# A change to a kernel

A Trainium2 kernel in Tile for eight cores. Each change is traced through the code before it is run; then its result is given, and at the end why.

## The inputs

From the reference program:

~~~python
kernel_name = 'mk_adj_preln_d2_adj_r2_7d0e90'
~~~

The reference program's inputs, by name, type and shape, before any split over the cores:

~~~text
x: bfloat16 [16, 512, 128]
adj: bfloat16 [512, 512]
L0_gnn_alpha_train: bfloat16 [512]
L0_gnn_w: bfloat16 [128, 128]
L0_gnn_d: bfloat16 [128]
L0_gnn_fc_in_w: bfloat16 [128, 128]
L0_gnn_fc_in_b: bfloat16 [128]
L1_gnn_Wc: bfloat16 [128, 128]
L1_gnn_bc: bfloat16 [128]
L1_gnn_g1: bfloat16 [128]
L1_gnn_be1: bfloat16 [128]
L1_gnn_Wq: bfloat16 [128, 128]
L1_gnn_Wk: bfloat16 [128, 128]
L1_gnn_Wv: bfloat16 [128, 128]
L1_gnn_Wo: bfloat16 [128, 128]
L1_gnn_bo: bfloat16 [128]
L1_gnn_g2: bfloat16 [128]
L1_gnn_be2: bfloat16 [128]
L1_gnn_W1: bfloat16 [128, 256]
L1_gnn_b1: bfloat16 [256]
L1_gnn_W2: bfloat16 [256, 128]
L1_gnn_b2: bfloat16 [128]
L1_gnn_g3: bfloat16 [128]
L1_gnn_be3: bfloat16 [128]
~~~

## The kernel

This version passes the check below.

~~~python
import contextlib
from math import comb
import concourse.bass as bass
from concourse import mybir
from concourse.replica_groups import get_cc_xor_peer_info
BF = mybir.dt.bfloat16
F = mybir.dt.float32
ALU = mybir.AluOpType
ACTF = mybir.ActivationFunctionType
AX = mybir.AxisListType
DT = 0.125
EPS = 1e-5
NEG = -30000.0
N_EIG = 6
def input_shard_spec():
    return {"x": (("core_a", "core_b", "hbm"), None, None)}
def kernel(tc, ins, outs):
    nc = tc.nc
    I = {k.replace("L0_gnn_", "a_").replace("L1_gnn_", ""): v for k, v in ins.items()}
    x_d, adj_d, out = I["x"], I["adj"], outs[0]
    V, S, G, P, SP = nc.vector, nc.scalar, nc.gpsimd, nc.tensor, nc.sync
    with (
        tc.sbuf_pool(name="cst", bufs=1) as cst,
        tc.sbuf_pool(name="wk", bufs=2) as wk,
        tc.psum_pool(name="ps", bufs=2) as ps,
        tc.psum_pool(name="pacc", bufs=1) as pacc,
        contextlib.ExitStack() as phase,
    ):
        phase.enter_context(tc.block(schedule_with_timeline_sim=True))
        def T(shape, dt=BF, name=None):
            return cst.tile(shape, dt, name=name)
        def W(shape, dt=BF, name=None, bufs=2):
            return wk.tile(shape, dt, name=name, bufs=bufs)
        def PS(shape, dt=F, tag="m"):
            return ps.tile(shape, dt, name=tag, tag=tag)
        def PX(shape, dt=F, tag="po"):
            return pacc.tile(shape, dt, name=tag, tag=tag)
        S.preload_act_table_set("natural_log_exp_and_others")
        pid = nc.partition_id()
        hi, lo2 = pid // 2, (pid % 2) * 2
        idn = T([128, 128], name="idn")
        G.memset(idn[:], 1.0)
        G.affine_select(out=idn[:], in_=idn[:], compare_op=ALU.is_equal, fill=0.0, base=0,
                        pattern=[[-1, 128]], channel_multiplier=1)
        xs = T([128, 2, 4, 128], name="xs")
        A = T([128, 4, 512], name="A")
        xv = x_d[:, :, :].rearrange("b (p t) d -> p b t d", t=4)
        av = adj_d[:, :].rearrange("(p t) m -> p t m", t=4)
        ac = T([128, 4], name="ac")
        w0 = T([128, 128], name="w0")
        colb = T([128, 10], name="colb")
        Wf = T([128, 128], name="Wf")
        def col(ap, i, n=1, eng=None):
            (eng or SP).dma_start(out=colb[:, i:i + n], in_=ap.rearrange("(k p) -> p k", p=128))
        SP.dma_start(out=A[:, 0:2], in_=av[:, 0:2])
        S.dma_start(out=A[:, 2:4], in_=av[:, 2:4])
        SP.dma_start(out=ac[:], in_=I["a_alpha_train"][:].rearrange("(p t) -> p t", t=4))
        S.dma_start(out=w0[:], in_=I["a_w"][:, :])
        col(I["a_d"][:], 0, eng=S)
        SP.dma_start(out=xs[:, 0], in_=xv[:, 0])
        SP.dma_start(out=xs[:, 1], in_=xv[:, 1])
        SP.dma_start(out=Wf[:], in_=I["a_fc_in_w"][:, :])
        col(I["a_fc_in_b"][:], 1)
        col(I["g1"][:], 2)
        col(I["be1"][:], 3)
        Wm = {}
        for n in ("Wc", "Wk", "Wq", "Wv", "Wo"):
            Wm[n] = T([128, 128], name=n)
            SP.dma_start(out=Wm[n][:], in_=I[n][:, :])
        rowt = T([128, 128], name="rowt")
        G.memset(rowt[:], 0.0)
        bro = T([128, 2, 128], name="bro")
        G.memset(bro[:], 0.0)
        col(I["g2"][:], 4)
        col(I["be2"][:], 5)
        col(I["b1"][:], 6, 2)
        SP.dma_start(out=bro[0:1, 0], in_=I["bc"][:].unsqueeze(0))
        SP.dma_start(out=bro[0:1, 1], in_=I["bo"][:].unsqueeze(0))
        SP.dma_start(out=rowt[0:1], in_=I["b2"][:].unsqueeze(0))
        SP.dma_start(out=rowt[1:2], in_=I["be2"][:].unsqueeze(0))
        W1 = T([128, 256], name="W1")
        SP.dma_start(out=W1[:], in_=I["W1"][:, :])
        W2 = T([128, 2, 128], name="W2")
        SP.dma_start(out=W2[:], in_=I["W2"][:, :].rearrange("(k p) d -> p k d", p=128))
        g3 = T([128, 128], name="g3")
        be3 = T([128, 128], name="be3")
        colf = T([128, 10], F, name="colf")
        warm = T([128, 512], name="warm")
        V.memset(warm[:], 0.0)
        nsel = T([128, 4, 128], name="nsel")
        V.memset(nsel[:], 0.0)
        ones = T([128, 128], name="ones")
        V.memset(ones[:], 1.0)
        epst = T([128, 1], F, name="epst")
        V.memset(epst[:], EPS)
        onef = T([128, 128], F, name="onef")
        V.memset(onef[:], 1.0)
        wps = PS([128, 512])
        for i in range(10):
            P.matmul(wps[:], lhsT=warm[:, 0:128], rhs=warm[:], start=True, stop=True)
        cc_ = T([128, 4], F, name="cc")
        V.tensor_scalar(cc_[:], ac[:], -1.0, 80.0, ALU.mult, ALU.min)
        S.activation(cc_[:], cc_[:], ACTF.Exp)
        V.tensor_scalar(cc_[:], cc_[:], 1.0, 2.0 / DT, ALU.add, ALU.mult)
        V.reciprocal(cc_[:], cc_[:])
        cch = T([128, 1], F, name="cch")
        V.tensor_copy(cch[:], cc_[:, bass.ds(hi, 1)])
        CIc = T([128, 128], name="CIc")
        V.tensor_scalar_mul(CIc[:], idn[:], cch[:, 0:1])
        nidn = T([128, 128], name="nidn")
        V.tensor_scalar_mul(nidn[:], idn[:], -1.0)
        V.tensor_copy(nsel[:, bass.ds(hi, 1), :], nidn[:].unsqueeze(1))
        CI = T([128, 4, 128], name="CI")
        for t in range(4):
            V.tensor_scalar_mul(CI[:, t], idn[:], cc_[:, t:t + 1])
        ccb = cc_[:].unsqueeze(2).to_broadcast([128, 4, 128])
        Av = A[:].rearrange("p t (q s) -> p t s q", s=4)
        Ah = T([128, 512], name="Ah")
        V.tensor_copy(Ah[:].unsqueeze(1), A[:, bass.ds(hi, 1), :])
        V.tensor_copy(colf[:, 0:1], colb[:, 0:1])
        dcl = T([128, 1], F, name="dcl")
        V.tensor_scalar(dcl[:], colf[:, 0:1], 0.0, 1.0, ALU.max, ALU.min)
        wp = PS([128, 128], BF)
        P.transpose(wp[:], w0[:], idn[:])
        wT = T([128, 128], name="wT")
        S.copy(wT[:], wp[:])
        wTd = T([128, 128], name="wTd")
        V.tensor_scalar(wTd[:], wT[:], dcl[:, 0:1], DT, ALU.mult, ALU.mult)
        R = T([128, 9, 128], name="R")
        G.tensor_copy(R[:, 0], idn[:])
        qp = PS([128, 128])
        P.matmul(qp[:], lhsT=wTd[:], rhs=wT[:], start=True, stop=True)
        V.scalar_tensor_tensor(R[:, 1], idn[:], 1.0 - DT, qp[:], ALU.mult, ALU.add)
        Ahv = Ah[:].rearrange("p (q s) -> p s q", s=4)
        p = PS([128, 4, 128], F, "s")
        for s in range(4):
            P.matmul(p[:, s], lhsT=Ahv[:, s], rhs=CIc[:], start=True, stop=False)
            P.matmul(p[:, s], lhsT=nsel[:, s], rhs=CIc[:], start=False, stop=True)
        for i in range(7):
            P.matmul(wps[:], lhsT=warm[:, 0:128], rhs=warm[:], start=True, stop=True)
        d_ = T([128, 4, 128], name="d1")
        V.tensor_tensor(d_[:], p[:], ccb, ALU.mult)
        P2g = T([128, 8, 2, 128], name="P2g")
        P3g = T([128, 8, 2, 128], name="P3g")
        hh = []
        for i in range(2):
            p = PS([128, 4, 128], F, "s")
            for m in range(4):
                for k in range(4):
                    P.matmul(p[:, m], lhsT=Av[:, k, m], rhs=d_[:, k], start=k == 0, stop=False)
                P.matmul(p[:, m], lhsT=nidn[:], rhs=d_[:, m], start=False, stop=True)
            h = T([128, 2, 128], name=f"Ph{i}")
            S.copy(h[:], p[:, bass.ds(lo2, 2), :])
            hh.append(h)
            if i == 0:
                d_ = T([128, 4, 128], name="d2")
                V.tensor_tensor(d_[:], p[:], ccb, ALU.mult)
        with tc.collective(replica_groups=[list(range(8))], shared_outs=[P2g[:], P3g[:]], sems=2) as cc:
            for i, (g, h) in enumerate(((P2g, hh[0]), (P3g, hh[1]))):
                cc.remote_dma_broadcast_einops(g[:].rearrange("p r s c -> p r (s c)"), h[:].rearrange("p s c -> p (s c)"),
                                               remote_sem=cc.sems[i], repeat="R p f -> S p R f")
            for i, g in enumerate((P2g, P3g)):
                cc.wait_inc(cc.sems[i], 16, acquire=[g[:]])
        def gt(g, s, n):
            return g[:, 2 * n + s // 2, s % 2]
        def gr(g, s):
            return g[:].rearrange("p (n h) s c -> p n h s c", h=2)[:, :, s // 2, s % 2]
        for a, lo, n in ((1, 1, 1), (2, 1, 2), (4, 1, 4)):
            p = PS([128, n, 128])
            P.matmul(p[:], lhsT=R[:, a], rhs=R[:, lo:lo + n], start=True, stop=True)
            V.tensor_copy(R[:, a + 1:a + 1 + n], p[:])
        AT = T([128, 4, 4, 128], name="AT")
        S2 = T([128, 4, 4, 128], name="S2")
        MB = T([128, 4, 512], name="MB")
        for s in range(4):
            p = PX([128, 4, 128], BF, "psm" if s % 2 else "po")
            for t in range(4):
                P.transpose(p[:, t], Av[:, t, s], idn[:])
            S.copy(AT[:, s], p[:])
            (V if s % 2 else G).tensor_tensor(S2[:, s], AT[:, s], Av[:, s], ALU.add)
        v = W([128, 4], name="v")
        V.memset(v[:], 1.0)
        irho = T([128, 1], F, name="irho")
        for it in range(N_EIG + 1):
            p = PX([128, 4])
            for j in range(4):
                for i in range(4):
                    P.matmul(p[:, j:j + 1], lhsT=S2[:, i, j], rhs=v[:, i:i + 1], start=i == 0, stop=i == 3)
            if it == N_EIG:
                break
            if it == 0:
                y = T([128, 4], F, name="y0")
                V.tensor_copy(y[:], p[:])
                tot = PX([128, 4])
                P.matmul(tot[:], lhsT=onef[:], rhs=y[:], start=True, stop=True)
                rt = T([128, 1], F, name="rtot")
                V.tensor_reduce(rt[:], tot[:], AX.X, ALU.add)
                V.tensor_scalar_mul(rt[:], rt[:], 1.0 / 512.0)
                V.reciprocal(irho[:], rt[:])
                p = y
            v = W([128, 4], name="v")
            V.tensor_scalar_mul(v[:], p[:], irho[:, 0:1])
        qd = T([128, 2, 4], F, name="qd")
        V.tensor_tensor(qd[:, 0], p[:], v[:], ALU.mult)
        V.tensor_tensor(qd[:, 1], v[:], v[:], ALU.mult)
        qs = T([128, 2], F, name="qs")
        V.tensor_reduce(qs[:], qd[:], AX.X, ALU.add)
        lp = PX([128, 2])
        P.matmul(lp[:], lhsT=onef[:], rhs=qs[:], start=True, stop=True)
        ld = T([128, 2], F, name="ld")
        V.tensor_copy(ld[:], lp[:])
        den = T([128, 1], F, name="den")
        V.scalar_tensor_tensor(den[:], ld[:, 1:2], 2e-8, ld[:, 0:1], ALU.mult, ALU.add)
        V.reciprocal(den[:], den[:])
        lam2 = T([128, 1], F, name="lam2")
        V.scalar_tensor_tensor(lam2[:], ld[:, 1:2], 4.0, den[:], ALU.mult, ALU.mult)
        def stats(src, mv, t0=0):
            st = W([128, 4, 6], F, name="st")
            for t in range(4):
                V.bn_stats(st[:, t], src[:, t])
            for t in range(4):
                V.bn_aggr(mv[:, t0 + t], st[:, t])
        def rstd_act(mv, n):
            ve = W([128, n], F, name=f"ve{n}")
            S.activation(ve[:], mv[:, :, 1], ACTF.Ln, bias=epst[:, 0:1])
            y = W([128, n], F, name=f"rs{n}", bufs=4)
            S.activation(y[:], ve[:], ACTF.Exp, scale=-0.5)
            return y
        def transpose4(src, tag):
            p = PS([128, 4, 128], BF, tag)
            for t in range(4):
                P.transpose(p[:, t], src[:, t], idn[:])
            return p
        mv8 = T([128, 8, 2], F, name="mv8")
        for b in range(2):
            stats(xs[:, b], mv8, 4 * b)
        rs8 = rstd_act(mv8, 8)
        nm8 = T([128, 4], F, name="nm8")
        V.scalar_tensor_tensor(nm8[:], mv8[:, 4:8, 0], -1.0, rs8[:, 4:8], ALU.mult, ALU.mult)
        x0 = []
        x0T = []
        for b in range(2):
            o = W([128, 4, 128], name="x0n")
            for t in range(4):
                j = 4 * b + t
                if b == 0:
                    V.tensor_scalar(o[:, t], xs[:, b, t], mv8[:, j, 0:1], rs8[:, j:j + 1], ALU.subtract, ALU.mult)
                else:
                    S.activation(o[:, t], xs[:, b, t], ACTF.Relu, scale=rs8[:, j:j + 1], bias=nm8[:, t:t + 1])
            if b == 0:
                V.tensor_scalar_max(o[:], o[:], 0.0)
            x0.append(o)
            tp = transpose4(o, "m")
            xt = W([128, 4, 128], name="x0T")
            (S.copy if b == 0 else V.tensor_copy)(xt[:], tp[:])
            x0T.append(xt)
        PT = T([128, 4, 4, 128], name="PT")
        for s2 in range(2):
            p = PS([128, 2, 4, 128], F, "s")
            for i in range(2):
                s = 2 * s2 + i
                for t in range(4):
                    P.matmul(p[:, i, t], lhsT=Av[:, t, s], rhs=CI[:, t], start=True, stop=t != s)
                    if t == s:
                        P.matmul(p[:, i, t], lhsT=nidn[:], rhs=CI[:, t], start=False, stop=True)
            S.copy(PT[:, 2 * s2:2 * s2 + 2], p[:])
        sid = {}
        for c in (1, 7, 6, 5, 15, 4, 10, 20, 3, 35, 2, 21):
            sid[c] = T([128, 128], name=f"sid{c}")
            V.tensor_scalar_mul(sid[c][:], idn[:], DT * c)
        sWf = {1: Wf}
        for c in (8, 28, 56, 70):
            sWf[c] = T([128, 128], name=f"sWf{c}")
            V.tensor_scalar_mul(sWf[c][:], Wf[:], float(c))
        Gm = T([128, 9, 128], name="Gm")
        for grp in ((6, 7, 8), (3, 4, 5), (0, 1, 2)):
            p = PS([128, 3, 128])
            for i, j in enumerate(grp):
                P.matmul(p[:, i], lhsT=sWf[comb(8, j)][:], rhs=R[:, 8 - j], start=True, stop=j > 7)
                for k in range(0, 8 - j):
                    P.matmul(p[:, i], lhsT=sid[comb(j + k, j)][:], rhs=R[:, k], start=False, stop=k == 7 - j)
            S.copy(Gm[:, grp[0]:grp[0] + 3], p[:])
        UT = T([128, 4, 128], name="UT")
        Bm = T([128, 128], name="Bm")
        def bias_chain():
            V.tensor_copy(colf[:, 1:2], colb[:, 1:2])
            U = T([128, 4, 9], name="U")
            V.memset(U[:, :, 0], 1.0)
            for j in range(2):
                p = PX([128, 4], F, "psm")
                for n in range(4):
                    for m in range(4):
                        P.matmul(p[:, n:n + 1], lhsT=PT[:, m, n], rhs=U[:, m, j:j + 1], start=m == 0, stop=m == 3)
                V.tensor_copy(U[:, :, j + 1], p[:])
            for j in range(2):
                p = PX([128, 4, 3], F, "psm")
                for n in range(4):
                    for m in range(4):
                        P.matmul(p[:, n], lhsT=gt(P3g, m, n), rhs=U[:, m, 3 * j:3 * j + 3], start=m == 0, stop=m == 3)
                V.tensor_copy(U[:, :, 3 * j + 3:3 * j + 6], p[:])
            G.memset(UT[:], 0.0)
            p = PX([9, 4, 128], BF, "psm")
            for n in range(4):
                P.transpose(p[:, n], U[:, n], idn[:])
            V.tensor_copy(UT[0:9], p[:])
            bz = T([128, 9, 9], name="bz")
            G.memset(bz[:], 0.0)
            for j in range(9):
                G.tensor_scalar_mul(bz[:, j, j:j + 1], colf[:, 1:2], float(comb(8, j)))
            G.memset(Bm[:], 0.0)
            p = PX([9, 128], F, "psm")
            for j in range(9):
                P.matmul(p[:], lhsT=bz[:, j], rhs=R[:, 8 - j], start=j == 0, stop=j == 8)
            V.tensor_copy(Bm[0:9], p[:])
        r = [None, None]
        xr = [None, None]
        VT = [[x0T[b]] for b in range(2)]
        TAG = ("s", "m")
        def baby(b, src, nm):
            p = PS([128, 4, 128], F, TAG[b])
            for s in range(4):
                P.matmul(p[:], lhsT=x0[b][:, s], rhs=src(s), start=s == 0, stop=s == 3)
            t_ = W([128, 4, 128], name=nm)
            S.copy(t_[:], p[:])
            VT[b].append(t_)
        def stage(b, i):
            p = PS([128, 4, 128], F, TAG[b])
            for t in range(4):
                for k in range(3):
                    P.matmul(p[:, t], lhsT=VT[b][k][:, t], rhs=Gm[:, 3 * i + k], start=k == 0, stop=i == 2 and k == 2)
                if i == 0:
                    P.matmul(p[:, t], lhsT=UT[:, t], rhs=Bm[:], start=False, stop=False)
                    P.matmul(p[:, t], lhsT=idn[:], rhs=xs[:, b, t], start=False, stop=False)
                if i < 2:
                    for s in range(4):
                        P.matmul(p[:, t], lhsT=gt(P3g, s, t), rhs=r[b][:, s], start=False, stop=s == 3)
            if i > 0:
                r[b] = W([128, 4, 128], name=f"r{b}")
                (V.tensor_copy if b else S.copy)(r[b][:], p[:])
            else:
                xr[b] = p
        def l0(b):
            baby(b, lambda s: PT[:, s], "V1T")
            baby(b, lambda s: gr(P2g, s), "V2T")
            stage(b, 2)
            if b == 0:
                bias_chain()
            stage(b, 1)
            stage(b, 0)
        V.tensor_copy(colf[:, 2:8], colb[:, 2:8])
        SP.dma_start(out=g3[:], in_=I["g3"][:].partition_broadcast(128))
        SP.dma_start(out=be3[:], in_=I["be3"][:].partition_broadcast(128))
        Cm = T([128, 128], name="Cm")
        V.tensor_scalar_add(Cm[:], idn[:], -1.0 / 128.0)
        onesD = T([128, 128], name="onesD")
        G.memset(onesD[:], 1.0 / 128.0)
        blk = T([128, 128], name="blk")
        G.memset(blk[:], 0.0)
        for h in range(4):
            G.memset(blk[32 * h:32 * h + 32, 32 * h:32 * h + 32], 1.0)
        zer = T([128, 128], name="zer")
        G.memset(zer[:], 0.0)
        idf = T([128, 128], F, name="idf")
        G.tensor_copy(idf[:], idn[:])
        self_ = T([128, 4, 128], F, name="self")
        G.memset(self_[:], 0.0)
        for h in range(4):
            G.memset(self_[32 * h:32 * h + 1, h], 1.0)
        pw = T([128, 1], F, name="pw")
        G.memset(pw[:], -0.5)
        eps3 = T([128, 1], F, name="eps3")
        V.memset(eps3[:], EPS)
        tiny = T([128, 1], F, name="tiny")
        V.memset(tiny[:], 1e-37)
        def centre(w_ap, nm, k=1):
            m = T([128, k], F, name=nm + "_m")
            V.tensor_reduce(m[:], w_ap, AX.X, ALU.add)
            V.tensor_scalar_mul(m[:], m[:], 1.0 / 128.0)
            o = T([128, k, 128], name=nm + "_c")
            for i in range(k):
                V.tensor_scalar(o[:, i], w_ap[:, i], m[:, i:i + 1], None, ALU.subtract)
            return o
        Wcc = centre(Wm["Wc"][:].unsqueeze(1), "Wc")
        Woc = centre(Wm["Wo"][:].unsqueeze(1), "Wo")
        W2c = centre(W2[:], "W2", 2)
        broc = centre(bro[:], "bro", 2)
        ones4 = T([128, 512], name="ones4")
        G.memset(ones4[:], 1.0)
        r2c = centre(rowt[:].unsqueeze(1), "rw")
        rows4 = T([128, 4, 128], name="rows4")
        G.tensor_copy(rows4[:], r2c[:].to_broadcast([128, 4, 128]))
        W1g = T([128, 256], name="W1g")
        V.tensor_scalar_mul(W1g[:], W1[:], colf[:, 4:5])
        D2 = T([128, 128], name="D2")
        V.tensor_scalar_mul(D2[:], Cm[:], colf[:, 4:5])
        g3b = g3[:].unsqueeze(1)
        rowsg = T([128, 4, 128], name="rowsg")
        G.tensor_tensor(rowsg[:], rows4[:], g3b.to_broadcast([128, 4, 128]), ALU.mult)
        W2g = T([128, 2, 128], name="W2g")
        G.tensor_tensor(W2g[:], W2c[:], g3b.to_broadcast([128, 2, 128]), ALU.mult)
        D2g = T([128, 128], name="D2g")
        G.tensor_tensor(D2g[:], D2[:], g3[:], ALU.mult)
        bvec = T([128, 2], F, name="bvec")
        p = PX([128, 2], F, "psm")
        for k in range(2):
            P.matmul(p[:, k:k + 1], lhsT=W1[:, k * 128:(k + 1) * 128], rhs=colb[:, 5:6], start=True, stop=True)
        V.tensor_tensor(bvec[:], p[:], colf[:, 6:8], ALU.add)
        SCL = 1.0 / (32.0 ** 0.5)
        LIM = 80.0 / SCL
        xb3 = [None, None]
        last_exp = [None]
        fl = [None]
        def fill(n, src):
            for _ in range(n if fl[0] is not None else 0):
                P.matmul(fl[0][:], lhsT=zer[:], rhs=src, start=True, stop=True)
        def t_rstd(yT, nm, tag, after=None, act_sq=False):
            sq = W([128, 512], name="sq")
            if act_sq:
                S.activation(sq[:], yT[:], ACTF.Square)
            else:
                yb = W([128, 512], name="yb")
                V.tensor_copy(yb[:], yT[:])
                V.tensor_tensor(sq[:], yb[:], yb[:], ALU.mult)
            vp = PS([128, 512], F, tag)
            P.matmul(vp[:], lhsT=onesD[:], rhs=sq[:], start=True, stop=True)
            fill(6, sq[:])
            lg = W([128, 512], F, name="lg")
            ln = S.activation(lg[:], vp[:], ACTF.Ln, bias=eps3[:, 0:1])
            if after is not None:
                tc.add_manual_dep(ln.ins, after.ins.name, NOSYNC, reason="one table switch")
            last_exp[0] = S.activation(lg[:], lg[:], ACTF.Exp, scale=-0.5)
            o = W([128, 4, 128], name=nm)
            V.tensor_tensor(o[:].rearrange("p a b -> p (a b)"), yT[:], lg[:], ALU.mult)
            fill(3, o[:].rearrange("p a b -> p (a b)"))
            return o
        def l1_pre(b, tag):
            fl[0] = PX([128, 512]) if b == 0 else None
            mv = W([128, 4, 2], F, name="mv", bufs=4)
            stats(xr[b], mv)
            xc = W([128, 2, 128], F, name="xc")
            if b == 0:
                for t in (0, 1):
                    V.tensor_scalar(xc[:, t], xr[b][:, t], mv[:, t, 0:1], 0.0, ALU.subtract, ALU.max)
            rs = rstd_act(mv, 4)
            nm = W([128, 4], F, name="nm")
            if b == 0:
                V.scalar_tensor_tensor(nm[:], mv[:, :, 0], -1.0, rs[:], ALU.mult, ALU.mult)
            else:
                G.tensor_tensor(nm[:], mv[:, :, 0], rs[:], ALU.mult)
                G.tensor_scalar_mul(nm[:], nm[:], -1.0)
            xh = W([128, 4, 128], name="xh")
            for t in ((2, 3) if b == 0 else range(4)):
                S.activation(xh[:, t], xr[b][:, t], ACTF.Relu, scale=rs[:, t:t + 1], bias=nm[:, t:t + 1])
            if b == 0:
                for t in (0, 1):
                    V.tensor_scalar_mul(xh[:, t], xc[:, t], rs[:, t:t + 1])
            tp = transpose4(xh, tag)
            xhT = W([128, 4, 128], name="xhT")
            S.copy(xhT[:], tp[:])
            p = PS([128, 4, 128], F, tag)
            for s in range(4):
                P.matmul(p[:], lhsT=xh[:, s], rhs=AT[:, s], start=s == 0, stop=s == 3)
            xb3[b] = W([128, 4, 128], F, name="xb3")
            V.tensor_tensor(xb3[b][:], xr[b][:], be3[:].unsqueeze(1).to_broadcast([128, 4, 128]), ALU.add)
            xpT = W([128, 4, 128], name="xpT")
            V.scalar_tensor_tensor(xpT[:], p[:], lam2[:, 0:1], xhT[:], ALU.mult, ALU.subtract)
            z = PS([128, 512], F, tag)
            P.matmul(z[:], lhsT=broc[:, 0], rhs=ones4[:], start=True, stop=False)
            P.matmul(z[:], lhsT=Wcc[:, 0], rhs=xpT[:], start=False, stop=True)
            zn = t_rstd(z, "zn", tag, act_sq=True)
            x1T = W([128, 4, 128], name="x1T")
            hT = W([128, 4, 128], name="hT")
            S.activation(hT[:], zn[:], ACTF.Relu, scale=colf[:, 2:3], bias=colf[:, 3:4])
            fill(3, hT[:])
            V.tensor_tensor(x1T[:], hT[:], xhT[:], ALU.add)
            qT = W([128, 512], name="qT")
            kT = W([128, 512], name="kT")
            p = PS([128, 512], F, tag)
            P.matmul(p[:], lhsT=Wm["Wq"][:], rhs=x1T[:], start=True, stop=True)
            S.copy(qT[:], p[:])
            p = PS([128, 512], F, tag)
            P.matmul(p[:], lhsT=Wm["Wk"][:], rhs=x1T[:], start=True, stop=True)
            V.tensor_copy(kT[:], p[:])
            sqq = W([128, 2, 512], name="sqq")
            V.tensor_tensor(sqq[:, 0], qT[:], qT[:], ALU.mult)
            V.tensor_tensor(sqq[:, 1], kT[:], kT[:], ALU.mult)
            p = PS([128, 512], F, tag)
            for i in range(2):
                P.matmul(p[:], lhsT=blk[:], rhs=sqq[:, i], start=i == 0, stop=i == 1)
            fill(3, sqq[:, 1])
            mx = W([128, 1], F, name="mx")
            V.tensor_reduce(mx[:], p[:], AX.X, ALU.max)
            safe = W([128, 1], F, name="safe")
            V.tensor_single_scalar(safe[:], mx[:], LIM, ALU.is_le)
            qg = W([128, 512], name="qg")
            V.tensor_scalar_mul(qg[:], qT[:], safe[:, 0:1])
            vv = W([128, 4, 128], name="vv")
            p = PS([128, 4, 128], F, tag)
            for t in range(4):
                P.matmul(p[:, t], lhsT=x1T[:, t], rhs=Wm["Wv"][:], start=True, stop=True)
            S.copy(vv[:], p[:])
            return dict(x1T=x1T, qT=qT, kT=kT, qg=qg, vv=vv, safe=safe)
        def attn(b, c):
            qg, kT, vv = c["qg"], c["kT"], c["vv"]
            po = PX([128, 512], F, "po")
            psm = PX([128, 512], F, "psm")
            Ep = None
            for i in range(7 * b):
                P.matmul(psm[:], lhsT=zer[:], rhs=qg[:], start=i == 0, stop=False)
            for mt in range(4):
                E = W([128, 4, 512], name="E", bufs=3)
                sp = [PS([128, 2, 512], F, "s") for _ in range(2)]
                for h in range(4):
                    P.matmul(sp[h // 2][:, h % 2], lhsT=kT[32 * h:32 * h + 32, mt * 128:(mt + 1) * 128],
                             rhs=qg[32 * h:32 * h + 32, :], start=True, stop=True, tile_position=(32 * h, 0))
                if Ep is not None and mt < 3:
                    for h in range(3 if b == 0 else 1):
                        P.matmul(po[:], lhsT=zer[:], rhs=Ep[:, h], start=False, stop=False)
                Ep = E
                for hp in range(2):
                    last_exp[0] = S.activation(E[:, 2 * hp:2 * hp + 2], sp[hp][:], ACTF.Exp, scale=SCL)
                    V.tensor_tensor(E[:, 2 * hp:2 * hp + 2], E[:, 2 * hp:2 * hp + 2],
                                    MB[:, mt].unsqueeze(1).to_broadcast([128, 2, 512]), ALU.mult)
                for h in range(4):
                    P.matmul(po[32 * h:32 * h + 32, :], lhsT=vv[:, mt, 32 * h:32 * h + 32], rhs=E[:, h],
                             start=mt == 0, stop=mt == 3, tile_position=(0, 32 * h))
                for h in range(4):
                    P.matmul(psm[32 * h:32 * h + 32, :], lhsT=ones[:, 0:32], rhs=E[:, h],
                             start=mt == 0 and b == 0, stop=mt == 3, tile_position=(0, 32 * h))
            rc = W([128, 512], F, name="rc")
            S.activation(rc[:], psm[:], ACTF.Ln, bias=tiny[:, 0:1])
            last_exp[0] = S.activation(rc[:], rc[:], ACTF.Exp, scale=-1.0)
            V.tensor_tensor(c["oT"][:], po[:], rc[:], ALU.mult)
        def exact_attn(b, c):
            def masked(mask):
                mk = W([128, 512], F, name="mk")
                V.tensor_single_scalar(mk[:], mask, 0.0, ALU.is_gt)
                ng = W([128, 512], F, name="ng")
                V.tensor_scalar(ng[:], mk[:], -1.0, 1e9, ALU.add, ALU.mult)
                def one(p):
                    sm = W([128, 512], F, name="sm")
                    V.scalar_tensor_tensor(sm[:], p, SCL, mk[:], ALU.mult, ALU.mult)
                    V.tensor_tensor(sm[:], sm[:], ng[:], ALU.add)
                    return sm
                return one
            def heads(lhs, rhs, i):
                sp = [PS([128, 2, 512], F, "s") for _ in range(2)]
                for h in range(4):
                    P.matmul(sp[h // 2][:, h % 2], lhsT=lhs[32 * h:32 * h + 32, i * 128:(i + 1) * 128],
                             rhs=rhs[32 * h:32 * h + 32, :], start=True, stop=True, tile_position=(32 * h, 0))
                return [sp[h // 2][:, h % 2] for h in range(4)]
            Mx = W([128, 4, 128], F, name="Mx", bufs=1)
            V.memset(Mx[:], 0.0)
            for nt in range(4):
                mk = W([128, 4, 128], name="mkn")
                V.tensor_copy(mk[:], Av[:, nt])
                one = masked(mk[:].rearrange("p a b -> p (a b)"))
                for h, p in enumerate(heads(c["qT"], c["kT"], nt)):
                    V.tensor_reduce(Mx[:, nt, 32 * h:32 * h + 1], one(p)[:], AX.X, ALU.max)
            p = PS([128, 4, 128], F, "m")
            for nt in range(4):
                P.matmul(p[:, nt], lhsT=Mx[:, nt], rhs=idf[:], start=True, stop=True)
            RM = W([128, 512], F, name="RM", bufs=1)
            V.tensor_copy(RM[:], p[:].rearrange("p a b -> p (a b)"))
            MX = W([128, 4, 512], F, name="MX", bufs=1)
            for h in range(4):
                p = PS([128, 512], F, "m")
                P.matmul(p[:], lhsT=self_[:, h], rhs=RM[:], start=True, stop=True)
                V.tensor_copy(MX[:, h], p[:])
            po = PX([128, 512], F, "po")
            psm = PX([128, 512], F, "psm")
            for mt in range(4):
                one = masked(MB[:, mt])
                for h, p in enumerate(heads(c["kT"], c["qT"], mt)):
                    sm = one(p)
                    V.tensor_tensor(sm[:], sm[:], MX[:, h], ALU.subtract)
                    e = W([128, 512], name="ee")
                    last_exp[0] = S.activation(e[:], sm[:], ACTF.Exp)
                    for o_, l in ((po, c["vv"][:, mt, 32 * h:32 * h + 32]), (psm, ones[:, 0:32])):
                        P.matmul(o_[32 * h:32 * h + 32, :], lhsT=l, rhs=e[:], start=mt == 0, stop=mt == 3,
                                 tile_position=(0, 32 * h))
            rc = W([128, 512], F, name="rc")
            V.reciprocal(rc[:], psm[:])
            V.tensor_tensor(c["oT"][:], po[:], rc[:], ALU.mult)
        def mid(b, c, tag, after=None):
            y = PS([128, 512], F, tag)
            P.matmul(y[:], lhsT=broc[:, 1], rhs=ones4[:], start=True, stop=False)
            P.matmul(y[:], lhsT=Cm[:], rhs=c["x1T"][:], start=False, stop=False)
            P.matmul(y[:], lhsT=Woc[:, 0], rhs=c["oT"][:], start=False, stop=True)
            return t_rstd(y, "x2T", tag, after, after is None)
        def ffn(b, x2T, tag, after):
            mT = W([128, 2, 4, 128], name="mT")
            for k in range(2):
                p = PS([128, 4, 128], F, tag)
                P.matmul(p[:], lhsT=W1g[:, k * 128:(k + 1) * 128], rhs=x2T[:], start=True, stop=True)
                ge = S.activation(mT[:, k], p[:], ACTF.Gelu, bias=bvec[:, k:k + 1])
                tc.add_manual_dep(ge.ins, after.ins.name, NOSYNC, reason="one table switch")
            return mT, ge
        NOSYNC = mybir.DependencyInfo(mybir.DependencyClass.NoSync, mybir.DependencyReason.DATA)
        def table(name, after):
            t = S.preload_act_table_set(name)
            tc.add_manual_dep(t.ins, after.ins.name, NOSYNC, reason="one table switch")
            return t
        def tail(b, x2T, mT, o, tag, after=None):
            if tag == "s":
                yy = PS([128, 2, 4, 128], F, "s")
                y = [yy[:, 0, 0:2], yy[:, 1, 0:2]]
                yg = PS([128, 4, 128], F, "s")
            else:
                y = [PS([128, 2, 128], F, "m")[:] for _ in range(2)]
                yg = PX([128, 4, 128], F, "po")
            for hf in range(2):
                P.matmul(y[hf], lhsT=ones[:], rhs=rows4[:, 0:2], start=True, stop=False)
                for t in range(2):
                    P.matmul(y[hf][:, t], lhsT=x2T[:, 2 * hf + t], rhs=D2[:], start=False, stop=False)
            for k in range(2):
                for t in (2, 0, 3, 1):
                    P.matmul(y[t // 2][:, t % 2], lhsT=mT[:, k, t], rhs=W2c[:, k], start=False, stop=k == 1 and t % 2 == 1)
            P.matmul(yg[:], lhsT=ones[:], rhs=rowsg[:], start=True, stop=False)
            for t in range(4):
                P.matmul(yg[:, t], lhsT=x2T[:, t], rhs=D2g[:], start=False, stop=False)
            for t in range(4):
                for k in range(2):
                    P.matmul(yg[:, t], lhsT=mT[:, k, t], rhs=W2g[:, k], start=False, stop=k == 1 and t == 3)
            mv = W([128, 4, 2], F, name="mv", bufs=4)
            st = W([128, 2, 6], F, name="st2")
            jk = W([128, 2, 128], name="jk")
            for t in range(2):
                S.activation(jk[:, t], y[1][:, t], ACTF.Square, scale=128.0 ** -0.5, accum_out=mv[:, 2 + t, 1:2])
                V.bn_stats(st[:, t], y[0][:, t])
            for t in range(2):
                V.bn_aggr(mv[:, t], st[:, t])
            ve = W([128, 4], F, name="vet")
            rs = W([128, 4], F, name="rst")
            if after is None:
                G.tensor_scalar_add(ve[:], mv[:, :, 1], EPS)
                G.tensor_tensor(rs[:], ve[:], pw[:, 0:1].to_broadcast([128, 4]), ALU.pow)
            else:
                l = S.activation(ve[:], mv[:, :, 1], ACTF.Ln, bias=eps3[:, 0:1])
                tc.add_manual_dep(l.ins, after.ins.name, NOSYNC, reason="one table switch")
                S.activation(rs[:], ve[:], ACTF.Exp, scale=-0.5)
            for t in range(4):
                V.scalar_tensor_tensor(o[:, t], yg[:, t], rs[:, t:t + 1], xb3[b][:, t], ALU.mult, ALU.add)
        gath = [T([128, 8, 512], name=f"gath{b}") for b in range(2)]
        for b in range(2):
            G.memset(gath[b][:], 0.0)
        rmx = T([128, 4, 256], name="rmx")
        V.tensor_tensor(rmx[:], A[:, :, 0:256], A[:, :, 256:512], ALU.max)
        V.tensor_tensor(rmx[:, :, 0:128], rmx[:, :, 0:128], rmx[:, :, 128:256], ALU.max)
        V.tensor_tensor(rmx[:, :, 0:64], rmx[:, :, 0:64], rmx[:, :, 64:128], ALU.max)
        V.tensor_tensor(rmx[:, :, 0:32], rmx[:, :, 0:32], rmx[:, :, 32:64], ALU.max)
        V.tensor_tensor(rmx[:, :, 0:16], rmx[:, :, 0:16], rmx[:, :, 16:32], ALU.max)
        rm4 = T([128, 4], F, name="rm4")
        V.tensor_reduce(rm4[:], rmx[:, :, 0:16], AX.X, ALU.max)
        dmin = T([128, 1], F, name="dmin")
        V.tensor_reduce(dmin[:], rm4[:], AX.X, ALU.min)
        l0(0)
        C = [l1_pre(0, "s")]
        l0(1)
        for s in range(4):
            V.tensor_single_scalar(MB[:, s], AT[:, s].rearrange("p a b -> p (a b)"), 0.0, ALU.is_gt)
        C.append(l1_pre(1, "m"))
        ov = out[:, :, :].rearrange("(r b) (p t) d -> b p r (t d)", b=2, t=4)
        for b in range(2):
            C[b]["oT"] = W([128, 512], name="oT")
            C[b]["o"] = W([128, 4, 128], name="o")
        u = T([128, 1], F, name="u")
        V.tensor_tensor(u[:], C[0]["safe"][:], C[1]["safe"][:], ALU.mult)
        V.tensor_scalar(dmin[:], dmin[:], 0.0, None, ALU.is_gt)
        V.tensor_tensor(u[:], u[:], dmin[:], ALU.mult)
        p = PS([128, 1], F, "m")
        P.matmul(p[:], lhsT=onef[:], rhs=u[:], start=True, stop=True)
        ui = T([128, 1], mybir.dt.int32, name="ui")
        V.tensor_single_scalar(ui[:], p[:], 127.5, ALU.is_gt)
        attn(0, C[0])
        x2a = mid(0, C[0], "m")
        attn(1, C[1])
        def tail_slow(b, x2T, mT, o, after):
            y = PS([128, 4, 128], F, "m")
            P.matmul(y[:], lhsT=ones[:], rhs=rows4[:], start=True, stop=False)
            for t in range(4):
                P.matmul(y[:, t], lhsT=x2T[:, t], rhs=D2[:], start=False, stop=False)
                for k in range(2):
                    P.matmul(y[:, t], lhsT=mT[:, k, t], rhs=W2c[:, k], start=False, stop=k == 1 and t == 3)
            mv = W([128, 4, 2], F, name="mv", bufs=4)
            stats(y, mv)
            ve = W([128, 4], F, name="vet")
            l = S.activation(ve[:], mv[:, :, 1], ACTF.Ln, bias=eps3[:, 0:1])
            tc.add_manual_dep(l.ins, after.ins.name, NOSYNC, reason="one table switch")
            rs = W([128, 4], F, name="rst")
            S.activation(rs[:], ve[:], ACTF.Exp, scale=-0.5)
            fg = W([128, 4, 128], F, name="fg", bufs=1)
            for t in range(4):
                V.scalar_tensor_tensor(fg[:, t], y[:, t], rs[:, t:t + 1], g3[:], ALU.mult, ALU.mult)
            V.tensor_tensor(o[:], fg[:], xb3[b][:], ALU.add)
        gt_ = table("gelu_and_others", last_exp[0])
        m0, ge = ffn(0, x2a, "m", gt_)
        x2b = mid(1, C[1], "s", table("natural_log_exp_and_others", ge))
        m1, _ = ffn(1, x2b, "s", table("gelu_and_others", last_exp[0]))
        tail(0, x2a, m0, C[0]["o"], "m")
        ok = nc.values_load(ui[0:1, 0:1], engines=[mybir.EngineType.PE, mybir.EngineType.Activation, mybir.EngineType.DVE],
                            min_val=0, max_val=1)
        def fallback(b):
            with tc.If(ok == 0):
                exact_attn(b, C[b])
                x2 = mid(b, C[b], "m")
                m, ge = ffn(b, x2, "m", last_exp[0])
                tail_slow(b, x2, m, C[b]["o"], table("natural_log_exp_and_others", ge))
        def deliver(cc, b):
            for arm in tc.SwitchCoreId([mybir.EngineType.Pool]):
                rank = arm.logical % 8
                if rank:
                    to = get_cc_xor_peer_info(arm.logical, rank, node_id_4=arm.node_id_4)
                    cc.remote_dma(gath[b][:, rank], C[b]["o"][:].rearrange("p t d -> p (t d)"), remote_sem=cc.sems[b],
                                  pid=to.peer_pid, routing_id=to.peer_routing_id, dma_engine_mask=to.peer_dma_mask)
                else:
                    if b == 0:
                        cc.wait_entry_barrier(synchronizes=[g[:] for g in gath])
                    inc = 0
                    for r in range(1, 8):
                        fr = get_cc_xor_peer_info(arm.logical + r, r, node_id_4=arm.node_id_4)
                        inc += bin(fr.peer_dma_mask).count("1")
                    cc.wait_inc(cc.sems[b], inc, acquire=[gath[b][:]])
            SP.dma_start(out=ov[b][:, 0], in_=C[b]["o"][:].rearrange("p t d -> p (t d)"))
            SP.dma_start(out=ov[b][:, 1:8], in_=gath[b][:, 1:8])
        phase.close()
        fallback(0)
        with tc.collective(replica_groups=[list(range(8))], shared_outs=[g[:] for g in gath], sems=2) as cc:
            deliver(cc, 0)
            with tc.block(schedule_with_timeline_sim=True):
                tail(1, x2b, m1, C[1]["o"], "s", S.preload_act_table_set("natural_log_exp_and_others"))
            fallback(1)
            deliver(cc, 1)
~~~

## The check

Each version is built for the chip and then run in the instruction-level simulator with its race detector on. The run must end, and the outputs must be finite and agree with the reference within bounds. A version can fail by a data race, a semaphore race, a deadlock, NaN or inf, wrong values, a read of memory that it has not written, or a refusal by the build. The simulator fills memory that was never written with NaN and refuses most reads of bytes that still belong to an earlier tile. Tile gives a tile its slot at its first write; tiles of one tag take their slots in the order in which the code first writes them, while other ready work may be reordered; a deadlock over slots is found when the kernel is built.

## Change 1, to the kernel above

~~~diff
--- before.py
+++ after.py
@@ -393,13 +393,16 @@
         V.tensor_scalar_mul(W1g[:], W1[:], colf[:, 4:5])
         D2 = T([128, 128], name="D2")
         V.tensor_scalar_mul(D2[:], Cm[:], colf[:, 4:5])
-        g3b = g3[:].unsqueeze(1)
-        rowsg = T([128, 4, 128], name="rowsg")
-        G.tensor_tensor(rowsg[:], rows4[:], g3b.to_broadcast([128, 4, 128]), ALU.mult)
-        W2g = T([128, 2, 128], name="W2g")
-        G.tensor_tensor(W2g[:], W2c[:], g3b.to_broadcast([128, 2, 128]), ALU.mult)
-        D2g = T([128, 128], name="D2g")
-        G.tensor_tensor(D2g[:], D2[:], g3[:], ALU.mult)
+        rowsyg = T([128, 4, 128], name="rowsyg")
+        D2yg = T([128, 2, 128], name="D2yg")
+        W2yg = T([128, 2, 2, 128], name="W2yg")
+        G.tensor_copy(D2yg[:, 0], D2[:])
+        G.tensor_tensor(D2yg[:, 1], D2[:], g3[:], ALU.mult)
+        for k in range(2):
+            G.tensor_copy(rowsyg[:, 2 * k], rows4[:, 0])
+            G.tensor_tensor(rowsyg[:, 2 * k + 1], rows4[:, 0], g3[:], ALU.mult)
+            G.tensor_copy(W2yg[:, k, 0], W2c[:, k])
+            G.tensor_tensor(W2yg[:, k, 1], W2c[:, k], g3[:], ALU.mult)
         bvec = T([128, 2], F, name="bvec")
         p = PX([128, 2], F, "psm")
         for k in range(2):
@@ -544,11 +547,11 @@
                     return sm
                 return one
             def heads(lhs, rhs, i):
-                sp = [PS([128, 2, 512], F, "s") for _ in range(2)]
                 for h in range(4):
-                    P.matmul(sp[h // 2][:, h % 2], lhsT=lhs[32 * h:32 * h + 32, i * 128:(i + 1) * 128],
-                             rhs=rhs[32 * h:32 * h + 32, :], start=True, stop=True, tile_position=(32 * h, 0))
-                return [sp[h // 2][:, h % 2] for h in range(4)]
+                    p = PS([128, 512], F, "m")
+                    P.matmul(p[:], lhsT=lhs[32 * h:32 * h + 32, i * 128:(i + 1) * 128], rhs=rhs[32 * h:32 * h + 32, :],
+                             start=True, stop=True, tile_position=(32 * h, 0))
+                    yield p[:]
             Mx = W([128, 4, 128], F, name="Mx", bufs=1)
             V.memset(Mx[:], 0.0)
             for nt in range(4):
@@ -601,34 +604,34 @@
             t = S.preload_act_table_set(name)
             tc.add_manual_dep(t.ins, after.ins.name, NOSYNC, reason="one table switch")
             return t
-        def tail(b, x2T, mT, o, tag, after=None):
+        def tail_a(b, x2T, tag):
             if tag == "s":
                 yy = PS([128, 2, 4, 128], F, "s")
-                y = [yy[:, 0, 0:2], yy[:, 1, 0:2]]
-                yg = PS([128, 4, 128], F, "s")
+                yy = [yy[:, hf] for hf in range(2)]
             else:
-                y = [PS([128, 2, 128], F, "m")[:] for _ in range(2)]
-                yg = PX([128, 4, 128], F, "po")
+                yy = [PS([128, 4, 128], F, "m")[:] for _ in range(2)]
             for hf in range(2):
-                P.matmul(y[hf], lhsT=ones[:], rhs=rows4[:, 0:2], start=True, stop=False)
+                P.matmul(yy[hf], lhsT=ones[:], rhs=rowsyg[:], start=True, stop=False)
                 for t in range(2):
-                    P.matmul(y[hf][:, t], lhsT=x2T[:, 2 * hf + t], rhs=D2[:], start=False, stop=False)
+                    P.matmul(yy[hf][:, 2 * t:2 * t + 2], lhsT=x2T[:, 2 * hf + t], rhs=D2yg[:], start=False, stop=False)
+            return yy
+        def tail(b, yy, mT, o, after=None):
             for k in range(2):
-                for t in (2, 0, 3, 1):
-                    P.matmul(y[t // 2][:, t % 2], lhsT=mT[:, k, t], rhs=W2c[:, k], start=False, stop=k == 1 and t % 2 == 1)
-            P.matmul(yg[:], lhsT=ones[:], rhs=rowsg[:], start=True, stop=False)
-            for t in range(4):
-                P.matmul(yg[:, t], lhsT=x2T[:, t], rhs=D2g[:], start=False, stop=False)
-            for t in range(4):
-                for k in range(2):
-                    P.matmul(yg[:, t], lhsT=mT[:, k, t], rhs=W2g[:, k], start=False, stop=k == 1 and t == 3)
+                for t in (2, 3, 0, 1):
+                    i = 2 * (t % 2)
+                    P.matmul(yy[t // 2][:, i:i + 2], lhsT=mT[:, k, t], rhs=W2yg[:, k], start=False, stop=k == 1 and t % 2 == 1)
+            y, yg = [[u_[:, 2 * t + k] for u_ in yy for t in range(2)] for k in range(2)]
             mv = W([128, 4, 2], F, name="mv", bufs=4)
-            st = W([128, 2, 6], F, name="st2")
+            st = W([128, 4, 6], F, name="st2")
             jk = W([128, 2, 128], name="jk")
+            act = after is not None
             for t in range(2):
-                S.activation(jk[:, t], y[1][:, t], ACTF.Square, scale=128.0 ** -0.5, accum_out=mv[:, 2 + t, 1:2])
-                V.bn_stats(st[:, t], y[0][:, t])
-            for t in range(2):
+                if act:
+                    S.activation(jk[:, t], y[2 + t], ACTF.Square, scale=128.0 ** -0.5, accum_out=mv[:, 2 + t, 1:2])
+                else:
+                    V.bn_stats(st[:, 2 + t], y[2 + t])
+                V.bn_stats(st[:, t], y[t])
+            for t in range(2 if act else 4):
                 V.bn_aggr(mv[:, t], st[:, t])
             ve = W([128, 4], F, name="vet")
             rs = W([128, 4], F, name="rst")
@@ -640,7 +643,7 @@
                 tc.add_manual_dep(l.ins, after.ins.name, NOSYNC, reason="one table switch")
                 S.activation(rs[:], ve[:], ACTF.Exp, scale=-0.5)
             for t in range(4):
-                V.scalar_tensor_tensor(o[:, t], yg[:, t], rs[:, t:t + 1], xb3[b][:, t], ALU.mult, ALU.add)
+                V.scalar_tensor_tensor(o[:, t], yg[t], rs[:, t:t + 1], xb3[b][:, t], ALU.mult, ALU.add)
         gath = [T([128, 8, 512], name=f"gath{b}") for b in range(2)]
         for b in range(2):
             G.memset(gath[b][:], 0.0)
@@ -697,7 +700,8 @@
         m0, ge = ffn(0, x2a, "m", gt_)
         x2b = mid(1, C[1], "s", table("natural_log_exp_and_others", ge))
         m1, _ = ffn(1, x2b, "s", table("gelu_and_others", last_exp[0]))
-        tail(0, x2a, m0, C[0]["o"], "m")
+        tail(0, tail_a(0, x2a, "m"), m0, C[0]["o"])
+        ya1 = tail_a(1, x2b, "s")
         ok = nc.values_load(ui[0:1, 0:1], engines=[mybir.EngineType.PE, mybir.EngineType.Activation, mybir.EngineType.DVE],
                             min_val=0, max_val=1)
         def fallback(b):
@@ -728,6 +732,6 @@
         with tc.collective(replica_groups=[list(range(8))], shared_outs=[g[:] for g in gath], sems=2) as cc:
             deliver(cc, 0)
             with tc.block(schedule_with_timeline_sim=True):
-                tail(1, x2b, m1, C[1]["o"], "s", S.preload_act_table_set("natural_log_exp_and_others"))
+                tail(1, ya1, m1, C[1]["o"], S.preload_act_table_set("natural_log_exp_and_others"))
             fallback(1)
             deliver(cc, 1)
~~~

### Trace

1. Hunks in order.
 - Constants: `rowsg`, `W2g`, `D2g` and `g3b` go. `rowsyg` [128,4,128], `D2yg` [128,2,128] and `W2yg` [128,2,2,128] come, written on GpSimd in SBUF.
 - `heads` becomes a generator. PSUM tag "s" (two banks a tile) gives way to one "m" tile per head.
 - `tail` splits into `tail_a`, which opens two accumulation banks from rows and `x2T`, and `tail`, which adds `mT` and normalises. Tag "po" is no longer used there. `st2` grows to [128,4,6].
 - The final STT reads `yg[t]` out of a list.
 - Call sites: `tail_a(0, x2a, "m")` is followed by `ya1 = tail_a(1, x2b, "s")`, before the branch.
 - In the collective, `tail(1, ya1, ...)` consumes `ya1`.

2. Names. Does any remaining line use a removed name? `rowsg`, `W2g` and `D2g` were read only in the old `tail`, and `g3b` only in the removed block. `tail_slow` reads `rows4`, `D2`, `W2c` and `g3`, all kept. The new call `tail(0, tail_a(...), m0, C[0]["o"])` fits `(b, yy, mT, o, after=None)`, and the second call passes the preload as `after`. No name is left dangling.

3. Are the new constants fully written?
 - `rowsyg`: k=0 writes slots 0 and 1, k=1 writes 2 and 3, so the layout is plain, times g3, plain, times g3.
 - `D2yg`: slot 0 is `D2`, slot 1 is `D2*g3`.
 - `W2yg[:, k, 0]` and `W2yg[:, k, 1]` are written for k=0 and 1.
 The sources `rows4`, `W2c` and `D2` are produced just above and `g3` by a DMA traced earlier. All operands are SBUF, bf16, partition start 0, so GpSimd meets no PSUM. Its read-after-write across Q7 cores does not arise: every copy stays on its own partitions. Tile puts the semaphores in for the rest.

4. Space. SBUF removed: 1024+512+256 B per partition. Added: 1024+512+1024 B, plus 64 B for two `st2` slots. Growth is under 1 KiB. A rough sum gives about 82 KiB for `cst` and 107 KiB for `wk`, well below the roughly 208 KiB usable. PSUM: "m" is 2×1 bank, "s" 2×2, "po" 1, "psm" 1, together 8; no tag's maximum grows, since `yy` for "s" is still [128,2,4,128] fp32, 4096 B.

5. Do the matmul shapes and columns agree? `tail_a`, hf=0: `ones` against `rowsyg[:]` writes 512 fp32, one whole bank, with start=True. t=0 adds 256 columns at slots 0:2 from `x2T[:, 0]`; t=1 adds at 2:4 from `x2T[:, 1]`. hf=1 does the same with `x2T[:, 2]` and `x2T[:, 3]` in the other bank. In `tail`, k=0, t=2: i=0, `yy[1][:, 0:2]`; t=3: i=2, `yy[1][:, 2:4]`; last trip k=1, t=1: `yy[0][:, 2:4]`, stop=True. The rhs `W2yg[:, k]` is [128,2,128], matching the output. Every token slot gets rows, D2 and two W2 terms, once each.

6. Accumulation bits. Could a later start=True clear a partial sum? Each bank gets exactly one start=True, which covers all its columns; the rest use start=False and add. The Trainium skill's PSUM page says the clearing region is one bank by the quadrants written, so another start would harm it only in the same bank. The two halves lie in separate banks. Between `tail_a(1)` and `tail(1)` stands only `fallback(0)`, followed in the next step.

7. `ya1` lives across `phase.close()` and the `tc.If`. Does anything ask for "s" meanwhile?
 - `exact_attn`: `heads` now takes `PS([128, 512], F, "m")`; the other PSUM tiles are "m", "po" and "psm".
 - `mid(b, C[b], "m")`, `ffn(b, x2, "m", ...)` and `tail_slow` all use "m".
 So no later "s" tile is requested at all, and the bank stays with `ya1`. Tags give distinct slots, so the fallback's start=True matmuls clear other banks. The old `heads` would have wanted both "s" slots; that is gone.

8. Slots of "m". The order is `mid(0)`: y, vp; `ffn(0)`: two tiles; `tail_a(0)`: two held together; then the fallback. The two `ffn` tiles are released by their Gelu, which needs `gt_` after `last_exp[0]`, independent of `tail_a`. `tail_a(0)` then holds both slots until the four STTs, and `tail(0)` asks for no third PSUM tile. No cycle. For "s", `ffn(1)` takes two that Gelu frees, and `ya1` takes one. `ffn(1)` is written before `ya1`, so `m1` does not wait for it.

9. The generator. Trip h=0: tile p0, matmul, yield, `one(p)` reads it on VectorE into `sm`; only then does the code create h=1's tile. h=2 reuses h=0's slot. Different row tiles in one bank are a hazard if their writes meet, per the PSUM page. Here h=2's first write waits for the release of h=0's tile, which follows VectorE's read and hence h=0's matmul. Adjacent heads sit in different banks. `heads` has its own local `p`, so `exact_attn`'s `p` is not disturbed; the loops run to exhaustion, so all four matmuls are traced.

10. Index lists: `y, yg = [[u_[:, 2 * t + k] for u_ in yy for t in range(2)] for k in range(2)]` gives y = bank 0 slots 0, 2, bank 1 slots 0, 2, and yg the odd slots. y[2] is token 2, matching `xb3[b][:, t]` and `rs[:, t:t+1]`. In `yy = [yy[:, hf] for hf in range(2)]` the right side is evaluated while `yy` is still the tile.

11. Statistics. b=0 (`act` false): four bn_stats into `st[:, 0..3]`, four bn_aggr, so all of `mv[:, :, 1]` is written before GpSimd reads it. `jk` is never written there; a tile takes a slot at its first write, so it takes none. b=1: `mv[:, 0:2]` by bn_aggr and `mv[:, 2:4, 1]` by accum_out of Square/128, right because the rows, D2 and W2c are centred. The unwritten `mv[:, 2+t, 0]` is never read. `st[:, 2:4]` is unwritten and unread.

12. PSUM engine conflicts in `tail(1)`: ScalarE reads bank 1, VectorE reads bank 0; the STTs on bank 1 need `rs`, produced through the Ln that needs ScalarE's accumulators. PE against readers of one bank is tracked by tensor and bank. Each STT has one PSUM input, `yg[t]`, and SBUF `xb3`, so the one-PSUM-tensor rule of the VectorE holds.

13. Work buffers: `x2T` and `mT` have two slots. `fallback(0)` takes the third of each, freed by `tail_a(0)` and `tail(0)`. `fallback(1)` takes the fourth, after `tail_a(1)` and `tail(1)`. `o` is written by `tail`, then by `fallback`, then delivered, unchanged.

14. Forecast: nothing found fails. The riskiest new access is `tail(1)` adding into `ya1` after the conditional block; `p = PS([128, 512], F, "m")` in `heads` closes it, leaving no "s" request in between. Some doubt remains about how the builder treats an open PSUM group carried over blocks. A pass is expected.

Verdict before the run: it passes the check (chance of passing: 89 in 100).

### Result

The version passed the check.

## Why change 1 passed

A near version deadlocked:

~~~text
concourse.bass_interp.DeadlockException: Deadlock detected!
Tile s_1541 (needed by I-1532, BassTileConditionalBlock from kernel.py::712) is waiting for a slot of tag 's' (without tag= or offset=, a tile's tag is its name) of pool 'ps' (bufs=2); all of that tag's slots are held by s_1507, s_1508.
If the tiles on a line above must be live at the same time, raise bufs= for their tag or give some of them another tag.
Core 0, ins I-1897, BassTileSwitchBlock from kernel.py::718 deadlocked waiting for instruction I-1894, InstTensorTensor from kernel.py::702 to complete in instruction I-1897
[cut]
~~~

From that version to this one (the hunks that bear on the fault; 3 others are left out):

~~~diff
--- before.py
+++ after.py
@@ -545,9 +548,9 @@
                 return one
             def heads(lhs, rhs, i):
-                sp = [PS([128, 2, 512], F, "s") for _ in range(2)]
                 for h in range(4):
-                    P.matmul(sp[h // 2][:, h % 2], lhsT=lhs[32 * h:32 * h + 32, i * 128:(i + 1) * 128],
-                             rhs=rhs[32 * h:32 * h + 32, :], start=True, stop=True, tile_position=(32 * h, 0))
-                return [sp[h // 2][:, h % 2] for h in range(4)]
+                    p = PS([128, 512], F, "m")
+                    P.matmul(p[:], lhsT=lhs[32 * h:32 * h + 32, i * 128:(i + 1) * 128], rhs=rhs[32 * h:32 * h + 32, :],
+                             start=True, stop=True, tile_position=(32 * h, 0))
+                    yield p[:]
             Mx = W([128, 4, 128], F, name="Mx", bufs=1)
             V.memset(Mx[:], 0.0)
@@ -605,25 +608,18 @@
             if tag == "s":
                 yy = PS([128, 2, 4, 128], F, "s")
-                y = [yy[:, 0, 0:2], yy[:, 1, 0:2]]
-                yg = PS([128, 4, 128], F, "s")
+                yy = [yy[:, hf] for hf in range(2)]
             else:
-                y = [PS([128, 2, 128], F, "m")[:] for _ in range(2)]
-                yg = PX([128, 4, 128], F, "po")
+                yy = [PS([128, 4, 128], F, "m")[:] for _ in range(2)]
             for hf in range(2):
-                P.matmul(y[hf], lhsT=ones[:], rhs=rows4[:, 0:2], start=True, stop=False)
+                P.matmul(yy[hf], lhsT=ones[:], rhs=rowsyg[:], start=True, stop=False)
                 for t in range(2):
-                    P.matmul(y[hf][:, t], lhsT=x2T[:, 2 * hf + t], rhs=D2[:], start=False, stop=False)
-            P.matmul(yg[:], lhsT=ones[:], rhs=rowsg[:], start=True, stop=False)
-            for t in range(4):
-                P.matmul(yg[:, t], lhsT=x2T[:, t], rhs=D2g[:], start=False, stop=False)
-            return y, yg
+                    P.matmul(yy[hf][:, 2 * t:2 * t + 2], lhsT=x2T[:, 2 * hf + t], rhs=D2yg[:], start=False, stop=False)
+            return yy
         def tail(b, yy, mT, o, after=None):
-            y, yg = yy
             for k in range(2):
-                for t in (2, 0, 3, 1):
-                    P.matmul(y[t // 2][:, t % 2], lhsT=mT[:, k, t], rhs=W2c[:, k], start=False, stop=k == 1 and t % 2 == 1)
-            for k in range(2):
-                for t in range(4):
-                    P.matmul(yg[:, t], lhsT=mT[:, k, t], rhs=W2g[:, k], start=False, stop=k == 1 and t == 3)
+                for t in (2, 3, 0, 1):
+                    i = 2 * (t % 2)
+                    P.matmul(yy[t // 2][:, i:i + 2], lhsT=mT[:, k, t], rhs=W2yg[:, k], start=False, stop=k == 1 and t % 2 == 1)
+            y, yg = [[u_[:, 2 * t + k] for u_ in yy for t in range(2)] for k in range(2)]
             mv = W([128, 4, 2], F, name="mv", bufs=4)
             st = W([128, 4, 6], F, name="st2")
~~~

The riskiest point is the PSUM tile `ya1`: `ya1 = tail_a(1, x2b, "s")` opens it before `fallback(0)`, and it is consumed only in `tail(1, ya1, ...)`, after it. A conditional is scheduled as one unit, so every slot it needs must come free before it runs.

In the near version `tail_a` took two "s" tiles, `yy` and `yg = PS([128, 4, 128], F, "s")`, and `heads` still asked for `sp = [PS([128, 2, 512], F, "s") for _ in range(2)]`. The message shows just that: `s_1541`, needed by the conditional block I-1532, waits while `s_1507` and `s_1508` hold both slots (likely `yy` and `yg`). Their release needs `tail(1)`, which is written after the conditional.

Here `heads` uses `p = PS([128, 512], F, "m")` and yields one head at a time, so no "s" tile is requested inside `fallback`. Packing `y` and `yg` into one "s" tile leaves one slot free, but the old `heads` keeps two alive, so packing alone looks insufficient (not run).

In the original kernel `tail(1, ...)` opened its "s" tiles after `fallback(0)` and finished with them before `fallback(1)`. The deciding rule, that a slot is freed only by its holder's last use, comes from the message and Tile's slot scheme. The build found the deadlock, so nothing reached a chip.

The trace in hindsight. The forecast was right. Step 7 decided it: it listed the tags used inside the fallback, found no "s" among them, and said that the old `heads` "would have wanted both "s" slots", as the near version's printed `heads` shows; its message confirms that the conditional block waits for an "s" slot.

Step 6 is false in "stands only `fallback(0)`": `nc.values_load` and `deliver(cc, 0)` also stand between `tail_a(1)` and `tail(1)`. Neither allocates a PSUM tile, so its conclusion holds. The byte counts of the removed and added tiles in step 4 recount correctly.

The run settles the doubt in step 14 about carrying an open accumulation group across the blocks, for the builder and simulator only.

To carry over. When a tile's first write is moved ahead of a conditional and its last use stays behind it, count the slots of its tag that the conditional itself requests, including those in its helpers. At the least, the held slots plus the requested live ones must fit in `bufs`.
